# A change to a kernel

A Trainium2 kernel in raw Bass. Each change is traced through the code before it is run; then its result is given, and at the end why.

## The inputs

From the reference program:

~~~python
kernel_name = 'mk_xattn_ffn_d1_seqx_r8_f024b9'
~~~

The reference program's inputs, by name, type and shape:

~~~text
x: float32 [8, 256, 256]
ctx_512: float32 [8, 64, 64]
L0_xattn_Wq: float32 [256, 256]
L0_xattn_Wkv_expand: float32 [512, 64]
L0_xattn_Wout: float32 [256, 256]
L0_ffn_w1: float32 [1024, 256]
L0_ffn_g1: float32 [256]
L0_ffn_w2: float32 [1024, 256]
L0_ffn_g2: float32 [256]
L0_ffn_w3: float32 [256, 1024]
L0_ffn_g3: float32 [1024]
~~~

## The kernel

This version passes the check below. Parts that the changes do not touch are left out, as marked.

~~~python
import concourse.bass as bass
from concourse import mybir
from contextlib import ExitStack
fp32 = mybir.dt.float32
bf16 = mybir.dt.bfloat16
i16 = mybir.dt.int16
ALU = mybir.AluOpType
ACT = mybir.ActivationFunctionType
AX = mybir.AxisListType
P = 128
ROUND = 1.5 * 2.0 ** 23
INT_BIAS = 0x4080
MASKED = -1.0e36
CLIP = 1e-4
def need(engine, semaphore, value):
    if isinstance(value, int) and value <= 0:
        return
    engine.wait_ge(semaphore, value)
def build_program(nc, x_d, xT_d, ctxT_d, wqT_d, wkvT_d, woutT_d, w1T_d, g1_d, w2T_d, g2_d, w3T_d, g3_d, out_d):
    B, S, D = x_d.shape
    L, _, _, SK = ctxT_d.shape
    H = g3_d.shape[0]
    NH = 16
    HD = D // NH
    TB = S // P
    DC = D // P
    HC = H // P
    HPC = NH // DC
    PR = HPC // 2
    BD = TB * D
    NT = B * TB
    WN = H * D // P
    BLK = WN // P
    stack = ExitStack()
    with stack:
        def sb(name, shape, dt=fp32):
            return stack.enter_context(nc.sbuf_tensor(name, shape, dt))
        def bank(name, columns=512):
            return stack.enter_context(nc.psum_tensor(name, [P, columns], fp32))
        def sem(name):
            return stack.enter_context(nc.semaphore(name))
        x_sb = sb("x_sb", [P, NT * D])
        xT = sb("xT", [P, B, DC, S])
        w_in = sb("w_in", [P, 3 * WN])
        g12 = sb("g12", [P, 2, D])
        g3b = sb("g3b", [P, H])
        ident = sb("ident", [P, P])
        ident_h = sb("ident_h", [P, P], bf16)
        ones = sb("ones", [P, P])
# ... lines 50 to 64 stand in the diff
        ln_rstd = sb("ln_rstd", [P, NT])
        neg_half = sb("neg_half", [P, NT])
        ln_eps = sb("ln_eps", [P, NT])
        qT = sb("qT", [P, DC, S])
        row_max = sb("row_max", [P, TB, NH])
        probs = sb("probs", [P, TB, NH * SK])
        half_sum = sb("half_sum", [P, TB, NH, SK // 2])
        row_sum = sb("row_sum", [P, TB, NH])
        recip = sb("recip", [P, TB, NH])
        recip_w = sb("recip_w", [P, TB, D])
        probsT = sb("probsT", [P, 2 * PR, S])
        recipT = sb("recipT", [P, DC, S])
        attnT = sb("attnT", [P, DC, S])
# ... lines 78 to 85 left out
        wT = sb("wT", [P, 3 * WN], bf16)
        wide = bank("wide", 2048)
        bank4, bank5, bank6, bank7 = bank("bank4"), bank("bank5"), bank("bank6"), bank("bank7")
        halves = (bank6, bank7)
        down_banks, hT_banks = (bank4, bank7), (bank5, bank6)
        x0_in, x12_in, x_in, wq_ld, ctx_ld, wkv_ld, wout_ld, g_ld = map(sem, (
            "x0_in", "x12_in", "x_in", "wq_ld", "ctx_ld", "wkv_ld", "wout_ld", "g_ld"))
        xT0_in, xT12_in, xT_in = sem("xT0_in"), sem("xT12_in"), sem("xT_in")
# ... lines 94 to 107 stand in the diff
        abs_done, wsum_done, ws_ready, small_ready, inv_step, inv_ready = map(sem, (
            "abs_done", "wsum_done", "ws_ready", "small_ready", "inv_step", "inv_ready"))
        ln_in, ln_out, ath_steps, ath_ready = map(sem, ("ln_in", "ln_out", "ath_steps", "ath_ready"))
        tanh_ready = sem("tanh_ready")
        tern_ready = [sem(f"tern{i}_ready") for i in (1, 2, 3)]
        FIRST = 5
        def from_(b, first):
            return not isinstance(b, int) or b >= first
        def tokens_of(T):
            return FIRST + (T - 1) // 3, (T - 1) % 3
        def live(b):
            return not isinstance(b, int) or b < B
        def u_of(b):
            return u_other if b >= FIRST and (b - FIRST) % 2 == 0 else u
        def u_before(b):
            return b - 1 if b < FIRST else None if b == FIRST else b - 2
        xc = sb("xc", [P, TB, D])
        u = sb("u", [P, TB, 2, D])
        u_max = sb("u_max", [P, 2 * NT])
        fb_bn = sb("fb_bn", [P, TB, 6])
        fb_mv = sb("fb_mv", [P, TB, 2])
# ... lines 129 to 138 left out
        dq_x = sb("dq_x", [P, B * TB * 2])
        root_x = sb("root_x", [P, B * TB * 2])
        round_c = sb("round_c", [P, 2])
        q_x = sb("q_x", [P, TB, 2, D])
        xqT = sb("xqT", [P, B * TB, 2 * DC, P], bf16)
# ... lines 144 to 162 left out
        u_other = xT[:].rearrange("p b c s -> p (b c s)")[:, 0:TB * 2 * D].rearrange("p (t w d) -> p t w d", t=TB, w=2)
        q_last = probs
        hT_last = half_sum[:].rearrange("p t n k -> p (t n k)").bitcast(bf16).rearrange("p (t n k) -> p t n k", t=2, k=P)
        y = sb("y", [P, 2, D])
        b_bn, b_stats, xc_ready, u_ready, b_ve, b_a, u_max_ready = map(sem, (
            "b_bn", "b_stats", "xc_ready", "u_ready", "b_ve", "b_a", "u_max_ready"))
        fbb_ready, mx_ready, rmx_ready, qsx_ready, dqx_ready, rootx_ready, boundx_ready = map(sem, (
            "fbb_ready", "mx_ready", "rmx_ready", "qsx_ready", "dqx_ready", "rootx_ready", "boundx_ready"))
        qx_ready, xT_done, xqT_ready = map(sem, ("qx_ready", "xT_done", "xqT_ready"))
        up1_done, up2_done, gate_ready, hh_ready, sq_ready, c_ready, cm_ready = map(sem, (
            "up1_done", "up2_done", "gate_ready", "hh_ready", "sq_ready", "c_ready", "cm_ready"))
        bound_ready, w_down_ready, ms_ready, r_ready, rmh_ready, qsh_ready, dqh_ready = map(sem, (
            "bound_ready", "w_down_ready", "ms_ready", "r_ready", "rmh_ready", "qsh_ready", "dqh_ready"))
        qh_ready, hT_done, hT_ready, down_done, y_ready = map(sem, (
            "qh_ready", "hT_done", "hT_ready", "down_done", "y_ready"))
        stored = (sem("stored_even"), sem("stored_odd"))
        last_c_ready = sem("last_c_ready")
        hT_in = (sem("hT_in_even"), sem("hT_in_odd"))
        cast_ready, ql_ready, lastT_done, lastT_ready = map(sem, (
            "cast_ready", "ql_ready", "lastT_done", "lastT_ready"))
        LAST = NT - 2
# ... lines 184 to 194 left out
        def tile_cols(b, t, n=D):
            return bass.ds(b * BD + t * D, n)
        with nc.Block() as block:
            @block.sync
            def _(sp):
                def load_x(b0, n):
                    return sp.dma_start(
                        x_sb[:, b0 * BD:(b0 + n) * BD].rearrange("p (n d) -> p n d", d=D),
# ... lines 203 to 212 left out
                load_x(3, B - 3).then_inc(x_in, 16)
# ... lines 214 to 216 left out
                load_xT(3, B - 3).then_inc(xT_in, 16)
# ... lines 218 to 220 left out
                def store(T, t):
                    need(sp, y_ready, T + 1)
                    sp.dma_start(out_d.rearrange("b s d -> (b s) d")[bass.ds(T * P, P), :],
# ... lines 224 to 233 left out
                for t in range(TB):
                    sp.wait_ge(stored[t], 16 * B)
            @block.gpsimd
            def _(pool):
# ... lines 238 to 241 left out
                g.memset(key_half[:], 1.0).then_inc(ones_set, 1)
# ... lines 243 to 249 left out
                g.memset(round_c[:, 1:2], -float(INT_BIAS))
                g.memset(ones[:], 1.0).then_inc(const_set, 1)
# ... lines 252 to 254 left out
                g.affine_select(out=mask_h[:], in_=mask_h[:], compare_op=ALU.is_ge, fill=MASKED, base=0,
                                pattern=[[0, 2 * DC], [-1, SK]], channel_multiplier=1).then_inc(const_set, 1)
                g.affine_select(out=head_of[:], in_=head_of[:], compare_op=ALU.is_ge, fill=0.0, base=0,
                                pattern=[[-HD, HPC]], channel_multiplier=1).then_inc(ones_set, 1)
                g.affine_select(out=key_half[:, 0:1], in_=key_half[:, 0:1], compare_op=ALU.is_ge, fill=0.0,
                                base=SK - 1, pattern=[[0, 1]], channel_multiplier=-1)
                g.affine_select(out=key_half[:, 1:2], in_=key_half[:, 1:2], compare_op=ALU.is_ge, fill=0.0,
                                base=-SK, pattern=[[0, 1]], channel_multiplier=1)
                pool.wait_ge(ones_set, 5)
                g.affine_select(out=head_of[:], in_=head_of[:], compare_op=ALU.is_ge, fill=0.0, base=HD - 1,
                                pattern=[[HD, HPC]], channel_multiplier=-1).then_inc(const_set, 1)
                def row_scales(wave, b, n):
                    cols = slice(b * TB, (b + n) * TB)
                    pool.wait_ge(stats_done, b + n)
                    g.tensor_tensor(out=ln_ve[:, cols], in0=ln_mv[:, cols, 1], in1=ln_eps[:, cols],
                                    op=ALU.add).then_inc(ve_done, 1)
# ... lines 271 to 298 stand in the diff
                    instruction.then_inc(ath_steps, 1)
                    pool.wait_ge(ath_steps, ath_step[0])
                sq, poly, log, diff = (w_tmp[:, n, :] for n in range(4))
                def log_inputs():
                    pool.wait_ge(ws_ready, 1)
                    step(g.tensor_scalar(w_ln[:, 0, :], w_s[:], 1.0, None, ALU.add))
                    g.tensor_scalar(w_ln[:, 1, :], w_s[:], -1.0, 1.0, ALU.mult, ALU.add).then_inc(ln_in, 1)
                    step(g.tensor_tensor(out=sq, in0=w_s[:], in1=w_s[:], op=ALU.mult))
                def series(terms):
                    for n in terms:
                        if n == 11:
                            step(g.tensor_scalar(poly, sq, 2.0 / 13, 2.0 / 11, ALU.mult, ALU.add))
                            continue
                        step(g.tensor_tensor(out=poly, in0=poly, in1=sq, op=ALU.mult))
                        step(g.tensor_scalar(poly, poly, 2.0 / n, None, ALU.add))
                        if n == 1:
                            step(g.tensor_tensor(out=poly, in0=poly, in1=w_s[:], op=ALU.mult))
# ... lines 316 to 318 left out
                def log_branch():
                    pool.wait_ge(ln_out, 1)
                    pool.wait_ge(small_ready, 1)
                    step(g.tensor_tensor(out=log, in0=w_ln[:, 0, :], in1=w_ln[:, 1, :], op=ALU.subtract))
                    step(g.tensor_tensor(out=diff, in0=poly, in1=log, op=ALU.subtract))
                    step(g.tensor_tensor(out=diff, in0=diff, in1=w_small[:], op=ALU.mult))
                    step(g.tensor_tensor(out=diff, in0=log, in1=diff, op=ALU.add))
                    g.tensor_scalar(w_ath[:], diff, 0.5 / 127, None, ALU.mult).then_inc(ath_ready, 1)
                    pool.wait_ge(ath_ready, 1)
                    g.tensor_scalar(w_down[:], w_ath[:, 2:3], CLIP / 127, None, ALU.mult).then_inc(w_down_ready, 1)
                    g.tensor_scalar(w_least[:], w_ath[:, 2:3], CLIP, None, ALU.mult).then_inc(w_down_ready, 1)
                def half_sums(b):
                    for t in range(TB):
                        need(pool, sums_ready, TB * (b - 1) + t + 1)
                        need(pool, probs_ready, 2 * b + t + 1)
                        e = probs[:, t, :].rearrange("p (n h k) -> p n h k", h=2, k=SK // 2)
                        g.tensor_tensor(out=half_sum[:, t, :, :], in0=e[:, :, 0, :], in1=e[:, :, 1, :],
                                        op=ALU.add).then_inc(half_ready, 1)
                def factor(b):
                    need(pool, b_stats, b + 1)
                    g.tensor_tensor(out=fb_ve[:], in0=fb_mv[:, :, 1], in1=one_eps[:], op=ALU.mult).then_inc(b_ve, 1)
# ... lines 340 to 342 left out
                    g.tensor_tensor(out=fb_a[:, bass.ds(b * TB, TB)], in0=fb_ve[:], in1=neg_half[:, 0:TB],
                                    op=ALU.pow).then_inc(b_a, 1)
                    need(pool, b_a, b + 1)
                    g.tensor_tensor(out=fb_bound[:], in0=fb_a[:, bass.ds(b * TB, TB)], in1=over_clip[:],
                                    op=ALU.mult).then_inc(fbb_ready, 1)
                def token_scale(b):
# ... lines 349 to 351 left out
                    for t in range(TB):
                        last = g.tensor_scalar(qs_x[:, t, :], rm_x[:, t, :], 127.0, fb_bound[:, t:t + 1], ALU.mult, ALU.min)
                    last.then_inc(qsx_ready, 1)
                def scaled_tile(b, t):
                    need(pool, xc_ready, b + 1)
                    if u_before(b) is not None:
                        need(pool, qx_ready, 2 * u_before(b) + t + 1)
                    g.tensor_tensor(out=u_of(b)[:, t, :, :], in0=xc[:, t, :].unsqueeze(1).to_broadcast([P, 2, D]),
                                    in1=g12[:], op=ALU.mult).then_inc(u_ready, 1)
# ... lines 361 to 375 stand in the diff
                        scaled(j - 2)
                    if j == 2:
                        series((11, 9, 7, 5))
                    if j == 3:
                        series((3, 1))
                    if j == 4:
                        log_branch()
                    if live(j + 1):
                        half_sums(j + 1)
                def gained(T, t):
                    need(pool, hh_ready, T + 1)
                    need(pool, qh_ready, min(T - 1, LAST))
                    g.tensor_tensor(out=c_h[:, t, :], in0=hh[:, t, :], in1=g3b[:], op=ALU.mult).then_inc(c_ready, 1)
                def scales(T, t, b):
# ... lines 390 to 397 left out
                    g.tensor_tensor(out=bound_h[:, t, :], in0=r_h[:, now].to_broadcast([P, 2]), in1=bound_x[:, T, :],
                                    op=ALU.mult).then_inc(bound_ready, 1)
                def slot(T, t, b):
# ... lines 401 to 405 left out
                    if T > 0 and a < B:
                        if step_ < 2:
                            scaled_tile(a, step_)
                        else:
                            if a > FIRST:
                                factor(a)
                            token_scale(a)
                half_sums(0)
# ... lines 414 to 428 stand in the diff
            def _(pe):
                def transpose(out, in_, n=P):
                    return nc.tensor.matmul(out, in_, ident[0:n, 0:n], is_transpose=True, start=True, stop=True)
                pe.wait_ge(ident_set, 1)
                def values_of(b, bank_):
                    for n in range(2):
                        last = nc.tensor.matmul(bank_[:, n * D:(n + 1) * D], ctxT[:, b + n, :, :],
                                                wkvT[:, D:2 * D], start=True, stop=True)
                    last.then_inc(v_done, 1)
                def query(b):
                    need(pe, rT_ready, b - 2)
                    for oc in range(DC):
                        for kc in range(DC):
                            last = nc.tensor.matmul(bank5[:, oc * S:(oc + 1) * S], wqT[:, kc, oc * P:(oc + 1) * P],
                                                    xT[:].rearrange("p b c s -> p (b c s)")[:, bass.ds((b * DC + kc) * S, S)], start=(kc == 0), stop=(kc == DC - 1))
                    last.then_inc(q_done, 1)
                def mask(b):
                    need(pe, shifted, 2 * b)
                    for r in range(PR):
                        nc.tensor.matmul(wide[:, r * 512:r * 512 + 2 * P], ident_h[:], mask_h[:],
# ... lines 449 to 461 stand in the diff
                    need(pe, probs_ready, 2 * b + t + 1)
                    for g in range(2):
                        need(pe, pT_ready, 4 * b + 2 * t + g - 1)
                        for i in range(PR):
                            n = g * PR + i
                            last = transpose(halves[g][:, i * P:(i + 1) * P], probs[:, t, n * P:(n + 1) * P])
# ... lines 468 to 479 stand in the diff
                    need(pe, recip_wide, b + 1)
                    if live(b + 2):
                        need(pe, qT_ready, b + 3)
                    for c in range(DC):
                        for t in range(TB):
                            last = transpose(bank5[:, c * S + t * P:c * S + (t + 1) * P], recip_w[:, t, c * P:(c + 1) * P])
                    last.then_inc(rT_done, 1)
                def project(b):
                    need(pe, attnT_ready, b + 1)
                    for t in range(TB):
                        for c in range(DC):
                            last = nc.tensor.matmul(bank4[:, t * D:(t + 1) * D], attnT[:, c, t * P:(t + 1) * P],
                                                    woutT[:, c, :], start=(c == 0), stop=(c == DC - 1))
                    last.then_inc(wo_done, 1)
                def keep_warm(n):
                    for _ in range(n):
                        nc.tensor.matmul(wide[:, 1536:1536 + P], ones[:], ones[:], start=True, stop=True)
                pe.wait_ge(const_set, 1)
                keep_warm(8)
                pe.wait_ge(wq_ld, 16)
                for kc in range(DC):
                    last = nc.tensor.matmul(bank7[:, 0:D], ones[:], wqT[:, kc, :], start=(kc == 0), stop=(kc == DC - 1))
                last.then_inc(wq_summed, 1)
                pe.wait_ge(ctx_ld, 16)
                pe.wait_ge(wkv_ld, 16)
                for c in range(DC):
                    last = nc.tensor.matmul(wide[:, (2 + c) * 512:(3 + c) * 512], wkvT[:, c * P:(c + 1) * P],
                                            ctxT[:, :, 0, :], start=True, stop=True)
                last.then_inc(kT_done, 1)
# ... lines 509 to 519 stand in the diff
                values_of(2, bank7)
                pe.wait_ge(v_set, 1)
                values_of(4, bank4)
                mask(1)
                def transposed(bank_, q, n):
                    return nc.tensor.matmul(bank_[:].bitcast(bf16)[:, n * P:(n + 1) * P], low_half(q), ident_h[:],
                                            is_transpose=True, start=True, stop=True)
                def tokens_T(b, bank_):
                    need(pe, xqT_ready, b)
                    for t in range(TB):
                        need(pe, qx_ready, 2 * b + t + 1)
                        for w in range(2):
                            for c in range(DC):
                                last = transposed(bank_, q_x[:, t, w, c * P:(c + 1) * P], (t * 2 + w) * DC + c)
                    last.then_inc(xT_done, 1)
                def weight_sum():
                    need(pe, bank4_free, 1)
                    pe.wait_ge(abs_done, 3)
                    nc.tensor.matmul(bank4[:, 0:3], ones[:], abs_sum[:], start=True, stop=True).then_inc(wsum_done, 1)
                def iteration(j):
                    if live(j + 1):
                        scores(j + 1)
                    if j == 0:
                        pe.wait_ge(v_set, 2)
# ... lines 544 to 546 left out
                    if from_(j, 1):
                        project(j - 1)
                    if from_(j, 3):
# ... lines 550 to 552 left out
                    if j == 0:
                        pe.wait_ge(v_set, 4)
                    if from_(j, 3):
                        need(pe, xqT_ready, j - 2)
                    if live(j + 2):
                        query(j + 2)
                    if live(j + 2):
# ... lines 560 to 570 left out
                for j in range(2, B - 1):
# ... lines 572 to 574 left out
                def xqT_cols(T, n):
                    return xqT[:].rearrange("p t n k -> p (t n k)")[:, bass.ds((T * 2 * DC + n) * P, P)]
                def up(T, t, b, w):
# ... lines 578 to 582 left out
                    w_cols = wT[:, w * WN:(w + 1) * WN].rearrange("p (c h) -> p c h", c=DC)
                    for n in range(H // 512):
                        for c in range(DC):
                            last = nc.tensor.matmul(wide[:, (w * 2 + n) * 512:(w * 2 + n + 1) * 512],
                                                    xqT_cols(T, w * DC + c), w_cols[:, c, n * 512:(n + 1) * 512],
                                                    start=(c == 0), stop=(c == DC - 1))
                    last.then_inc((up1_done, up2_done)[w], 1)
                def last_hidden_T(T, t):
                    need(pe, ql_ready, T + 1 - LAST)
                    for n in range(HC):
                        last = transposed(hT_banks[t], q_last[:, t, n * P:(n + 1) * P], n)
                    last.then_inc(lastT_done, 1)
                def down(T, t):
# ... lines 596 to 599 left out
                    if T == 0:
                        need(pe, bank4_free, B)
                    need(pe, y_ready, T - 1)
                    for n in range(HC):
                        last = nc.tensor.matmul(down_banks[t][:, 0:D], (hT if T < LAST else hT_last)[:, t, n, :],
                                                wT[:, 2 * WN + n * D:2 * WN + (n + 1) * D],
                                                start=(n == 0), stop=(n == HC - 1))
                    last.then_inc(down_done, 1)
                def slot(T, t, b):
# ... lines 609 to 620 left out
                    if step_ == 1 and a - 1 < B:
                        tokens_T(a - 1, hT_banks[a % 2])
                probs_T(7, 0)
                need(pe, shifted, 2 * B)
# ... lines 625 to 636 left out
            def _(act):
                a = nc.scalar
                def query_copy(b):
                    need(act, q_done, b + 1)
                    need(act, scores_done, b)
                    a.copy(qT[:].rearrange("p c s -> p (c s)"), bank5[:]).then_inc(qT_ready, 1)
                def probs_T_copy(b, t):
                    for g in range(2):
                        need(act, pT_done, 4 * b + 2 * t + g + 1)
                        a.copy(probsT[:, g * PR:(g + 1) * PR, t * P:(t + 1) * P],
                               halves[g][:].rearrange("p (n s) -> p n s", s=P)).then_inc(pT_ready, 1)
                def recip_widen(b):
                    need(act, recip_ready, b + 1)
                    a.copy(recip_w[:].rearrange("p t (n d) -> p (t n) d", d=HD),
                           recip[:].rearrange("p t n -> p (t n)").unsqueeze(2).to_broadcast(
                               [P, TB * NH, HD])).then_inc(recip_wide, 1)
                def recip_T_copy(b):
                    need(act, rT_done, b + 1)
                    a.copy(recipT[:].rearrange("p c s -> p (c s)"), bank5[:]).then_inc(rT_ready, 1)
                def exponentials(b, t):
                    need(act, shifted, 2 * b + t + 1)
                    a.activation(probs[:, t, :], probs[:, t, :], ACT.Exp,
                                 scale=ln_rstd[:, bass.ds(2 * b + t, 1)]).then_inc(probs_ready, 1)
                def abs_sums(i):
                    a.activation(wT[:, bass.ds(i * WN, WN)], w_in[:, bass.ds(i * WN, WN)], ACT.Abs,
                                 accum_out=abs_sum[:, bass.ds(i, 1)]).then_inc(abs_done, 1)
                def weight_sums(i):
                    act.wait_ge(w_ld[i], 16)
                    abs_sums(i)
                def weight_tanh(i):
                    a.activation(tern[i], w_in[:, bass.ds(i * WN, WN)], ACT.Tanh,
                                 scale=w_inv[:, bass.ds(i, 1)]).then_inc(tanh_ready, 1)
# ... lines 669 to 679 stand in the diff
                act.wait_ge(rstd_done, 1)
                exponentials(0, 0)
                values_copy(2, bank7)
                exponentials(0, 1)
                values_copy(4, bank4)
                def quantise(b):
                    need(act, u_ready, 2 * b + 2)
                    need(act, qsx_ready, b + 1)
                    need(act, xT_done, b)
                    for t in range(TB):
                        for w in range(2):
                            last = a.activation(q_x[:, t, w, :], u_of(b)[:, t, w, :], ACT.Identity,
                                                scale=qs_x[:, t, w:w + 1], bias=round_c[:, 0:1])
                        last.then_inc(qx_ready, 1)
                def tokens_T_copy(b, bank_):
                    need(act, xT_done, b + 1)
                    n = TB * 2 * DC * P
                    a.activation(xqT[:].rearrange("p t n k -> p (t n k)")[:, bass.ds(b * n, n)], bank_[:].bitcast(i16),
                                 ACT.Identity, bias=round_c[:, 1:2]).then_inc(xqT_ready, 1)
                def iteration(j):
                    if from_(j, 2):
                        recip_T_copy(j - 1)
                    if j < 5:
                        weight_tanh(j - 2)
                    if from_(j, 3):
# ... lines 705 to 707 left out
                    if from_(j, 3):
# ... lines 709 to 711 left out
                    query_copy(j + 2)
# ... lines 713 to 721 left out
                query_copy(2)
                recip_T_copy(0)
                weight_sums(1)
                recip_widen(1)
                probs_T_copy(1, 0)
                weight_sums(2)
                exponentials(2, 0)
                exponentials(2, 1)
                query_copy(3)
                probs_T_copy(1, 1)
# ... lines 732 to 745 stand in the diff
                def silu(T, t, b):
                    need(act, up1_done, T + 1)
                    need(act, dqx_ready, b + 1)
                    a.activation(gate[:, t, :], wide[:, 0:H], ACT.Silu,
                                 scale=dq_x[:, bass.ds(2 * T, 1)]).then_inc(gate_ready, 1)
                def square(T, t, b):
                    need(act, hh_ready, T + 1)
                    need(act, rootx_ready, b + 1)
                    a.activation(sq_junk[:, t, :], hh[:, t, :], ACT.Square, scale=root_x[:, bass.ds(2 * T + 1, 1)],
                                 accum_out=sum_sq[:, t:t + 1]).then_inc(sq_ready, 1)
                def quantise_hidden(T, t):
                    need(act, qsh_ready, T + 1)
                    need(act, hT_in[t], 16 * (T // 2))
                    a.activation(q_h[:, t, :], c_h[:, t, :], ACT.Copy, scale=qs_h[:, t:t + 1]).then_inc(qh_ready, 1)
# ... lines 760 to 763 left out
                def slot(T, t, b):
# ... lines 765 to 773 left out
                    if step_ == 0 and a - 1 < B:
                        quantise(a - 1)
                    if step_ == 1 and a - 1 < B:
# ... lines 777 to 795 left out
            def _(dve):
                v = nc.vector
                def measure(b):
                    for t in range(TB):
                        v.bn_stats(ln_bn[:, TB * b + t, :], x_sb[:, tile_cols(b, t)]).then_inc(bn_done, 1)
                    need(dve, bn_done, 2 * b + 2)
                def aggregate(b):
                    for t in range(TB):
                        last = v.bn_aggr(ln_mv[:, TB * b + t, :], ln_bn[:, TB * b + t, :])
                    last.then_inc(stats_done, 1)
                def by_head(ap, t):
                    return ap[:].rearrange("p (r t n k) -> p r t n k", r=PR, t=TB, k=SK)[:, :, t, :, :]
                def by_pair(ap):
                    return ap.rearrange("p (r n) -> p r n", r=PR)
                def maximum(b, t):
                    need(dve, scores_done, b + 1)
                    v.tensor_reduce(out=by_pair(row_max[:, t, :]), in_=by_head(wide, t), op=ALU.max,
                                    axis=AX.X).then_inc(max_ready, 1)
                def shift(b, t):
                    need(dve, max_ready, 2 * b + t + 1)
                    need(dve, pT_done, 4 * b - 2 + 2 * t if not isinstance(b, int) or b else 0)
                    v.tensor_tensor(probs[:, t, :].rearrange("p (r n k) -> p r n k", r=PR, k=SK), by_head(wide, t),
                                    by_pair(row_max[:, t, :]).unsqueeze(3).to_broadcast([P, PR, 2 * DC, SK]),
                                    ALU.subtract).then_inc(shifted, 1)
                def sums(b):
                    for t in range(TB):
                        need(dve, half_ready, TB * b + t + 1)
# ... lines 823 to 825 left out
                    need(dve, recip_wide, b)
                    v.reciprocal(recip[:], row_sum[:]).then_inc(recip_ready, 1)
                def divide(b):
                    need(dve, pv_done, b + 1)
                    need(dve, rT_ready, b + 1)
                    v.tensor_tensor(attnT[:].rearrange("p c s -> p (c s)"), bank4[:],
                                    recipT[:].rearrange("p c s -> p (c s)"), ALU.mult).then_inc(attnT_ready, 1)
                def residual(b):
                    need(dve, wo_done, b + 1)
                    cols = bass.ds(b * BD, BD)
                    v.tensor_tensor(x_sb[:, cols], bank4[:], x_sb[:, cols], ALU.add).then_inc(bank4_free, 1)
                dve.wait_ge(ident_set, 1)
                v.tensor_copy(ident_h[:], ident[:]).then_inc(cast_set, 1)
# ... lines 839 to 860 stand in the diff
                    need(dve, b_bn, 2 * b + 2)
                def aggregate_sum(b):
                    for t in range(TB):
                        last = v.bn_aggr(fb_mv[:, t, :], fb_bn[:, t, :])
                    last.then_inc(b_stats, 1)
                def centre(b):
                    need(dve, b_stats, b + 1)
                    for t in range(TB):
                        last = v.tensor_scalar(xc[:, t, :], x_sb[:, tile_cols(b, t)], fb_mv[:, t, 0:1], None,
                                               ALU.subtract)
                    last.then_inc(xc_ready, 1)
                def token_max(b):
                    need(dve, u_ready, 2 * b + 2)
                    v.tensor_reduce(out=u_max[:, bass.ds(b * 2 * TB, 2 * TB)].rearrange("p (t w) -> p t w", w=2), in_=u_of(b)[:, :, :, :],
                                    op=ALU.max, axis=AX.X, apply_absolute_value=True).then_inc(u_max_ready, 1)
                def token_recip(b):
                    need(dve, u_max_ready, b + 1)
                    need(dve, qsx_ready, b)
                    v.reciprocal(rm_x[:].rearrange("p t w -> p (t w)"),
                                 u_max[:, bass.ds(b * 2 * TB, 2 * TB)]).then_inc(rmx_ready, 1)
                def dequant(b, n):
# ... lines 882 to 884 left out
                    v.tensor_tensor(m_x[:, tiles, :], u_max[:, cols].rearrange("p (t w) -> p t w", w=2),
                                    fb_a[:, tiles].unsqueeze(2).to_broadcast([P, n * TB, 2]), ALU.mult).then_inc(mx_ready, n)
                    dve.wait_ge(mx_ready, b + n)
                    v.scalar_tensor_tensor(out=dq_x[:, cols].rearrange("p (t w) -> p t w", w=2), in0=m_x[:, tiles, :],
                                           scalar=CLIP, in1=w_ath[:, 0:2].unsqueeze(1).to_broadcast([P, n * TB, 2]),
                                           op0=ALU.max, op1=ALU.mult).then_inc(dqx_ready, n)
                    dve.wait_ge(dqx_ready, b + n)
                    v.tensor_scalar(root_x[:, cols], dq_x[:, cols], float(H) ** -0.5, None,
                                    ALU.mult).then_inc(rootx_ready, n)
                    v.tensor_scalar(bound_x[:, tiles, 0], dq_x[:, cols].rearrange("p (t w) -> p t w", w=2)[:, :, 1],
                                    127 / CLIP, None, ALU.mult).then_inc(boundx_ready, n)
                    dve.wait_ge(boundx_ready, 2 * b + n)
                    v.tensor_scalar(bound_x[:, tiles, 1], bound_x[:, tiles, 0], w_down[:], None,
                                    ALU.mult).then_inc(boundx_ready, n)
                def iteration(j):
                    front = from_(j, 2)
                    sums(j)
                    if from_(j, 1):
# ... lines 903 to 907 left out
                    if from_(j, 1):
# ... lines 909 to 911 left out
                        weight_scales()
                    if from_(j, 1):
                        measure_sum(j - 1)
                    if front:
                        token_max(j - 2)
                    if j == B - 2:
                        divide(j)
                    elif from_(j, 1):
# ... lines 920 to 926 stand in the diff
                    dve.wait_ge(wsum_done, 1)
                    v.tensor_scalar(w_s[:], bank4[:, 0:3], 1.0 / (H * D), None, ALU.mult).then_inc(ws_ready, 1)
                    dve.wait_ge(ws_ready, 1)
                    v.tensor_scalar(w_small[:], w_s[:], 0.25, None, ALU.is_lt).then_inc(small_ready, 1)
                    v.tensor_scalar(w_inv[:], w_s[:], 1e-8, None, ALU.add).then_inc(inv_step, 1)
                    dve.wait_ge(inv_step, 1)
                    v.reciprocal(w_inv[:], w_inv[:]).then_inc(inv_ready, 1)
                dve.wait_ge(x_in, 16)
                for b in (3, 4):
                    measure(b)
                    aggregate(b)
# ... lines 938 to 942 left out
                for b in range(5, B):
                    measure(b)
                    aggregate(b)
                for j in range(1, B - 2):
# ... lines 947 to 950 left out
                def gated(T, t):
                    need(dve, gate_ready, T + 1)
                    need(dve, up2_done, T + 1)
                    v.tensor_tensor(hh[:, t, :], gate[:, t, :], wide[:, H:2 * H], ALU.mult).then_inc(hh_ready, 1)
                def gained(T, t):
                    need(dve, hh_ready, T + 1)
                    need(dve, qh_ready, T - 1)
                    v.tensor_tensor(c_h[:, t, :], hh[:, t, :], g3b[:], ALU.mult).then_inc(last_c_ready, 1)
# ... lines 959 to 963 left out
                def quantise_last(T, t):
                    need(dve, qsh_ready, T + 1)
                    v.tensor_scalar(q_last[:, t, :], c_h[:, t, :], qs_h[:, t:t + 1], ROUND + INT_BIAS, ALU.mult,
# ... lines 967 to 977 left out
                def hidden_scale(T, t):
# ... lines 979 to 982 left out
                    v.tensor_scalar(qs_h[:, one], rm_h[:, one], 127.0, bound_h[:, t, 0:1], ALU.mult, ALU.min).then_inc(qsh_ready, 1)
                def hidden_worth(T, t):
                    one = slice(t, t + 1)
                    need(dve, y_ready, T - 3)
                    v.tensor_scalar(dq_h[:, T % 4:T % 4 + 1], c_max[:, one], bound_h[:, t, 1:2], w_least[:], ALU.mult,
                                    ALU.max).then_inc(dqh_ready, 1)
                def finish(T, t, b):
# ... lines 990 to 992 left out
                    v.scalar_tensor_tensor(out=y[:, t, :], in0=down_banks[t][:, 0:D], scalar=dq_h[:, T % 4:T % 4 + 1],
                                           in1=x_sb[:, bass.ds(T * D, D)], op0=ALU.mult,
                                           op1=ALU.add).then_inc(y_ready, 1)
                def slot(T, t, b):
# ... lines 997 to 1012 left out
                    if step_ == 2 and a < B:
                        token_max(a)
                        token_recip(a)
                    if step_ == 0 and FIRST + 1 < a < B:
# ... lines 1017 to 1025 left out
                    if step_ == 0 and FIRST + 1 < a < B:
                        need(dve, fbb_ready, a)
                        aggregate_sum(a)
                    if step_ == 0 and FIRST < a < B:
                        centre(a)
                    if step_ == 1 and a - 1 in (5, 7):
                        dequant(a - 2, 2)
                    if T == 1:
                        residual(7)
                sums(7)
                residual(6)
                gated(0, 0)
                need(dve, bank4_free, FIRST + 2)
                measure_sum(FIRST + 1)
                need(dve, fbb_ready, FIRST + 1)
                aggregate_sum(FIRST + 1)
                divide(7)
                schedule(slot)
def _layouts(x, ctx, wq, wkv, wout, w1, g1, w2, g2, w3, g3):
    import numpy as np
    def chunks(w):
        return w.T.reshape(w.shape[1] // P, P, w.shape[0]).transpose(1, 0, 2)
    def by_pair(w):
        return w.reshape(*w.shape[:-1], 4, 2, 32).swapaxes(-2, -3).reshape(w.shape)
    D = x.shape[2]
    wkvT = wkv.T
    return {
        "x": x,
        "xT": x.reshape(x.shape[0], x.shape[1], D // P, P).transpose(3, 0, 2, 1),
        "ctxT": np.repeat(ctx.transpose(2, 0, 1)[:, :, None, :], 2, axis=2),
        "wqT": by_pair(chunks(wq)),
        "wkvT": np.concatenate([by_pair(wkvT[:, :D]), wkvT[:, D:]], axis=1),
# ... lines 1058 to 1078 left out
~~~

## The check

Each version is built for the chip and then run in the instruction-level simulator with its race detector on. The run must end, and the outputs must be finite and agree with the reference within bounds. A version can fail by a data race, a semaphore race, a deadlock, NaN or inf, wrong values, a read of memory that it has not written, or a refusal by the build. The simulator fills memory that was never written with NaN and refuses most reads of bytes that still belong to an earlier tile.

## Change 1, to the kernel above

~~~diff
--- before.py
+++ after.py
@@ -50,15 +50,14 @@
         mask_h = sb("mask_h", [P, 2 * DC, SK], bf16)
         head_of = sb("head_of", [P, HPC])
         half_of = sb("half_of", [P, 2])
+        key_scale = sb("key_scale", [P, 2])
         key_half = sb("key_half", [P, 2])
         wqT = sb("wqT", [P, DC, D])
         woutT = sb("woutT", [P, DC, D])
         wkvT = sb("wkvT", [L, 2 * D])
         ctxT = sb("ctxT", [L, B, 2, SK])
-        kT = sb("kT", [P, DC, B * SK])
-        v_all = sb("v_all", [P, B, D])
-        k_pair = sb("k_pair", [P, DC, 2, SK])
-        v_pair = sb("v_pair", [P, 2 * PR, 2, HD])
+        k_pair = sb("k_pair", [P, DC, B, 2, SK])
+        v_pair = sb("v_pair", [P, B, 2 * PR, 2, HD])
         ln_bn = sb("ln_bn", [P, NT, 6])
         ln_mv = sb("ln_mv", [P, NT, 2])
         ln_ve = sb("ln_ve", [P, NT])
@@ -94,14 +93,15 @@
         w_ld = [sem(f"w{i}_ld") for i in (1, 2, 3)]
         ones_set, const_set, ident_set, cast_set = map(sem, (
             "ones_set", "const_set", "ident_set", "cast_set"))
-        wq_summed, wq_centred, kT_done, kT_set, v_done, v_set = map(sem, (
-            "wq_summed", "wq_centred", "kT_done", "kT_set", "v_done", "v_set"))
+        wq_summed, wq_centred, kT_done, k_set, v_done, v_set = map(sem, (
+            "wq_summed", "wq_centred", "kT_done", "k_set", "v_done", "v_set"))
         bn_done, stats_done, ve_done, rstd_done = map(sem, (
             "bn_done", "stats_done", "ve_done", "rstd_done"))
-        q_done, qT_ready, kp_ready, vp_ready = map(sem, ("q_done", "qT_ready", "kp_ready", "vp_ready"))
+        q_done, qT_ready = map(sem, ("q_done", "qT_ready"))
         scores_done, max_ready, shifted, probs_ready, sums_ready, recip_ready = map(sem, (
             "scores_done", "max_ready", "shifted", "probs_ready", "sums_ready", "recip_ready"))
-        recip_wide, half_of_set, half_ready = sem("recip_wide"), sem("half_of_set"), sem("half_ready")
+        recip_wide, half_of_set, key_scale_set, half_ready = map(sem, (
+            "recip_wide", "half_of_set", "key_scale_set", "half_ready"))
         pT_done, pT_ready, pv_done, rT_done, rT_ready, attnT_ready = map(sem, (
             "pT_done", "pT_ready", "pv_done", "rT_done", "rT_ready", "attnT_ready"))
         wo_done, bank4_free = sem("wo_done"), sem("bank4_free")
@@ -271,28 +271,9 @@
                     pool.wait_ge(ve_done, wave)
                     g.tensor_tensor(out=ln_rstd[:, cols], in0=ln_ve[:, cols], in1=neg_half[:, cols],
                                     op=ALU.pow).then_inc(rstd_done, 1)
-                def keys(b):
-                    need(pool, scores_done, b)
-                    g.tensor_tensor(
-                        out=k_pair[:], in0=kT[:, :, bass.ds(b * SK, SK)].unsqueeze(2).to_broadcast([P, DC, 2, SK]),
-                        in1=half_of[:].unsqueeze(1).unsqueeze(3).to_broadcast([P, DC, 2, SK]),
-                        op=ALU.mult).then_inc(kp_ready, 1)
-                def values(b):
-                    need(pool, pv_done, b)
-                    v = v_all[:].rearrange("p b d -> p (b d)")[:, bass.ds(b * D, D)]
-                    g.tensor_tensor(
-                        out=v_pair[:], in0=v.rearrange("p (n h d) -> p n h d", h=2, d=HD),
-                        in1=key_half[:].unsqueeze(1).unsqueeze(3).to_broadcast([P, 2 * PR, 2, HD]),
-                        op=ALU.mult).then_inc(vp_ready, 1)
                 pool.wait_ge(const_set, 3)
                 row_scales(1, 0, 1)
-                pool.wait_ge(kT_set, 2)
-                pool.wait_ge(half_of_set, 1)
-                keys(0)
                 row_scales(2, 1, 2)
-                keys(1)
-                pool.wait_ge(v_set, 1)
-                values(0)
                 ath_step = [0]
                 def step(instruction):
                     ath_step[0] += 1
@@ -361,15 +342,18 @@
                 def scaled(b):
                     for t in range(TB):
                         scaled_tile(b, t)
+                def pool_centre(b):
+                    need(pool, b_stats, b + 1)
+                    for t in range(TB):
+                        last = g.tensor_scalar(xc[:, t, :], x_sb[:, tile_cols(b, t)], fb_mv[:, t, 0:1], None,
+                                               ALU.subtract)
+                    last.then_inc(xc_ready, 1)
                 def iteration(j):
                     if from_(j, 3):
                         token_scale(j - 3)
-                    if from_(j, 1):
-                        values(j)
                     if from_(j, 2):
                         factor(j - 2)
-                    if live(j + 2):
-                        keys(j + 2)
+                        pool_centre(j - 2)
                     if 0 <= j - 4 < 3:
                         ternary(j - 4)
                     if from_(j, 2):
@@ -414,15 +398,14 @@
                 row_scales(3, 3, 2)
                 iteration(0)
                 row_scales(4, 5, B - 5)
-                pool.wait_ge(v_set, 4)
                 pool.wait_ge(g_ld, 48)
                 iteration(1)
                 log_inputs()
                 for j in range(2, B - 1):
                     iteration(j)
                 token_scale(4)
-                values(7)
                 factor(5)
+                pool_centre(5)
                 slot(0, 0, 0)
                 schedule(slot)
             @block.tensor
@@ -449,13 +432,12 @@
                                          start=True, stop=True)
                 def scores(b):
                     need(pe, qT_ready, b + 1)
-                    need(pe, kp_ready, b + 1)
                     for t in range(TB):
                         for c in range(DC):
                             for r in range(PR):
                                 rows, at = slice(32 * r, 32 * r + 32), r * 512 + (t * DC + c) * P
                                 last = nc.tensor.matmul(wide[:, at:at + P], qT[rows, c, t * P:(t + 1) * P],
-                                                        k_pair[rows, c, :, :], start=(t == 1), stop=True,
+                                                        k_pair[rows, c, b, :, :], start=(t == 1), stop=True,
                                                         skip_group_check=True)
                     last.then_inc(scores_done, 1)
                 def probs_T(b, t):
@@ -468,12 +450,12 @@
                         last.then_inc(pT_done, 1)
                 def weigh(b):
                     need(pe, pT_ready, 4 * b + 4)
-                    need(pe, vp_ready, b + 1)
+                    need(pe, v_set, min(b // 2 + 1, 4))
                     need(pe, bank4_free, b)
                     for c in range(DC):
                         for r in range(PR):
                             last = nc.tensor.matmul(bank4[32 * r:32 * r + 32, c * S:(c + 1) * S],
-                                                    v_pair[:, c * PR + r, :, :], probsT[:, c * PR + r, :],
+                                                    v_pair[:, b, c * PR + r, :, :], probsT[:, c * PR + r, :],
                                                     start=True, stop=True)
                     last.then_inc(pv_done, 1)
                 def recip_T(b):
@@ -509,11 +491,12 @@
                 pe.wait_ge(xT0_in, 16)
                 pe.wait_ge(wq_centred, 1)
                 query(0)
-                pe.wait_ge(kT_set, 2)
+                pe.wait_ge(k_set, 2)
                 pe.wait_ge(cast_set, 1)
                 pe.wait_ge(const_set, 3)
                 mask(0)
                 scores(0)
+                pe.wait_ge(k_set, 4)
                 pe.wait_ge(xT12_in, 16)
                 query(1)
                 values_of(0, bank4)
@@ -669,11 +652,24 @@
                 act.dma_start(wqT[:], wqT_d).then_inc(wq_ld, 16)
                 act.dma_start(wkvT[:], wkvT_d).then_inc(wkv_ld, 16)
                 act.wait_ge(kT_done, 1)
-                a.activation(kT[:, 1, :], wide[:, 1536:2048], ACT.Copy, scale=float(HD) ** -0.5).then_inc(kT_set, 1)
+                act.wait_ge(key_scale_set, 1)
+                def keys_copy(b, n):
+                    for h in range(2):
+                        last = a.activation(k_pair[:, 1, b:b + n, h, :],
+                                            wide[:, 1536 + b * SK:1536 + (b + n) * SK].rearrange("p (b k) -> p b k", k=SK),
+                                            ACT.Copy, scale=key_scale[:, h:h + 1])
+                    last.then_inc(k_set, 1)
                 def values_copy(b, bank_):
                     act.wait_ge(v_done, b // 2 + 1)
-                    a.copy(v_all[:, b:b + 2, :].rearrange("p b d -> p (b d)"), bank_[:]).then_inc(v_set, 1)
+                    for h in range(2):
+                        last = a.activation(v_pair[:, b:b + 2, :, h, :].rearrange("p b n d -> p (b n) d"),
+                                            bank_[:].rearrange("p (n h d) -> p n h d", h=2, d=HD)[:, :, h, :],
+                                            ACT.Copy, scale=key_half[:, h:h + 1])
+                    last.then_inc(v_set, 1)
+                keys_copy(0, 2)
                 query_copy(0)
+                keys_copy(2, B - 2)
+                act.wait_ge(const_set, 3)
                 query_copy(1)
                 values_copy(0, bank4)
                 act.wait_ge(const_set, 3)
@@ -732,14 +728,14 @@
                 recip_T_copy(1)
                 act.wait_ge(ln_in, 1)
                 a.activation(w_ln[:], w_ln[:], ACT.Ln).then_inc(ln_out, 1)
+                act.wait_ge(inv_ready, 1)
+                weight_tanh(0)
                 recip_widen(2)
                 probs_T_copy(2, 0)
-                act.wait_ge(inv_ready, 1)
-                weight_tanh(0)
                 act.wait_ge(rstd_done, 4)
                 exponentials(3, 0)
+                query_copy(4)
                 exponentials(3, 1)
-                query_copy(4)
                 probs_T_copy(2, 1)
                 for j in range(3, B - 2):
                     iteration(j)
@@ -839,22 +835,33 @@
                 dve.wait_ge(const_set, 3)
                 v.tensor_reduce(out=half_of[:], in_=head_of[:].rearrange("p (r h) -> p h r", h=2), op=ALU.add,
                                 axis=AX.X).then_inc(half_of_set, 1)
+                dve.wait_ge(half_of_set, 1)
+                v.tensor_scalar(key_scale[:], half_of[:], float(HD) ** -0.5, None, ALU.mult).then_inc(key_scale_set, 1)
                 dve.wait_ge(wq_summed, 1)
                 v.scalar_tensor_tensor(out=wqT[:], in0=bank7[:, 0:D].unsqueeze(1).to_broadcast([P, DC, D]),
                                        scalar=-1.0 / D, in1=wqT[:], op0=ALU.mult, op1=ALU.add).then_inc(wq_centred, 1)
                 dve.wait_ge(kT_done, 1)
-                v.tensor_scalar(kT[:, 0, :], wide[:, 1024:1536], float(HD) ** -0.5, None, ALU.mult).then_inc(kT_set, 1)
+                dve.wait_ge(key_scale_set, 1)
+                def keys(b, n):
+                    for h in range(2):
+                        last = v.tensor_scalar(k_pair[:, 0, b:b + n, h, :],
+                                               wide[:, 1024 + b * SK:1024 + (b + n) * SK].rearrange("p (b k) -> p b k", k=SK),
+                                               key_scale[:, h:h + 1], None, ALU.mult)
+                    last.then_inc(k_set, 1)
+                keys(0, 2)
                 dve.wait_ge(x0_in, 16)
                 measure(0)
                 aggregate(0)
+                keys(2, B - 2)
                 dve.wait_ge(x12_in, 16)
-                for b in (1, 2):
-                    measure(b)
-                    aggregate(b)
+                measure(1)
                 maximum(0, 0)
                 maximum(0, 1)
                 shift(0, 0)
                 shift(0, 1)
+                aggregate(1)
+                measure(2)
+                aggregate(2)
                 def measure_sum(b):
                     for t in range(TB):
                         v.bn_stats(fb_bn[:, t, :], x_sb[:, tile_cols(b, t)]).then_inc(b_bn, 1)
@@ -920,7 +927,6 @@
                         need(dve, b_bn, 2)
                     if from_(j, 1):
                         aggregate_sum(j - 1)
-                        centre(j - 1)
                     if front:
                         token_recip(j - 2)
                 def weight_scales():
~~~

### Trace

Step 1. The hunks, in order.
- Buffers: `kT` and `v_all` go; `k_pair` becomes [P, DC, B, 2, SK], `v_pair` [P, B, 2*PR, 2, HD]; `key_scale` is new.
- Semaphores: `kT_set` becomes `k_set`; `kp_ready` and `vp_ready` go; `key_scale_set` is new.
- Pool: `keys` and `values` go, with their waits on `scores_done`, `pv_done`, `kT_set`, `half_of_set`, `v_set`; `pool_centre` is added on `xc`, `fb_mv`, `xc_ready`.
- PE: `scores` loses `kp_ready` and indexes `b`; `weigh` waits on `v_set`; the prologue waits `k_set` 2, then 4 after `scores(0)`.
- ACT: `keys_copy` twice; `values_copy` writes `v_pair` scaled by `key_half`; `weight_tanh(0)` and `query_copy(4)` move.
- DVE: `key_scale`, `keys` twice, `measure`/`aggregate` reordered, `centre(j - 1)` leaves `iteration`.

Step 2. Shapes first. `by_head` splits a 512-column bank of `wide` into t=2, n=2*DC and k=SK, and `P` columns hold 2*SK. So SK=64, DC=2, and the calls on batch 7 give B=8. `bank5` holds DC*S = 512 columns, so S=256 and D=256; HPC=8 and PR=4. The key product fills `wide[:, (2 + c) * 512:(3 + c) * 512]`: c=0 is bank 2 (columns 1024–1535), c=1 is bank 3 (1536–2047), 64 columns per batch.

Step 3. New operands. `key_scale[:, h:h + 1]` is a [P,1] fp32 pointer scalar in SBUF, and DVE or ACT reads of PSUM into SBUF are allowed. `key_scale` is written by DVE after `half_of_set`, and ACT waits `key_scale_set`; that name is covered. `key_half` is finished on Pool before the last `head_of` select, whose increment ACT awaits as `const_set` 3. The two `key_half` selects carry no increment of their own. The Trainium skill calls the GpSimd queue strict FIFO, and each core keeps its own partitions, so nothing decisive is visible there.

Step 4. Are all reads of the key product finished before PE reuses banks 2 and 3? Formerly each engine made one copy of all 512 columns and incremented `kT_set` once, so the wait for 2 covered both banks. Now `keys(0, 2)` on DVE reads only 1024–1151 and `keys_copy(0, 2)` on ACT only 1536–1663. The rest, 1152–1535 and 1664–2047, is read by `keys(2, B - 2)` and `keys_copy(2, B - 2)`.

PE runs `query(0)`, `pe.wait_ge(k_set, 2)`, `cast_set`, `const_set`, `mask(0)`, `scores(0)`, and only then `pe.wait_ge(k_set, 4)`. `mask(0)` has `need(pe, shifted, 0)`, which returns without waiting. Its output is `wide[:, r * 512:r * 512 + 2 * P]` for r = 0..3: r=2 writes 1024–1279 and r=3 writes 1536–1791. Columns 1152–1279 and 1664–1791 are the keys of batches 2 and 3, still to be copied. `scores(0)` then writes at `r * 512 + (t * DC + c) * P`, which covers 0–511 of every bank, so the keys of batches 4 to 7 go too.

Step 5. Does some other wait delay `mask(0)` until the later copies are done? On ACT the order is `keys_copy(0, 2)`, `query_copy(0)`, `keys_copy(2, B - 2)`. `query_copy(0)` waits `q_done` 1, which PE posts at the end of `query(0)`. From there PE needs only `k_set` 2 and the set-up semaphores before `mask(0)`. So as ACT begins `query_copy(0)`, PE is free to issue the mask, with `keys_copy(2, 6)` still queued behind that copy.

`scores(0)` waits `qT_ready` 1, which ACT posts immediately before `keys_copy(2, 6)`; that orders it after `query_copy(0)` and not after the key copy. On DVE, `keys(2, 6)` stands behind `dve.wait_ge(x0_in, 16)` and `measure(0)`, and PE waits on neither. Nothing orders these reads with the PE writes.

The skill's PSUM page says a TensorE write and a ScalarE or VectorE access of one bank and quadrant at the same time is a collision that the hardware does not arbitrate. Here even the same bytes are involved. The suspicion stands as a finding.

Step 6. Is `k_set` >= 2 at least unambiguous? DVE increments it twice and ACT twice. If the x load lands early, DVE alone can bring it to 2 before `keys_copy(0, 2)` completes on ACT. That depends on timing: DVE's second increment follows two statistics instructions, while ACT has two short copies. It is a possible semaphore race, behind the certain overlap of step 5.

Step 7. `weigh` waits `v_set` at min(b//2+1, 4): b=0 gives 1, b=2 gives 2, b=7 gives 4. `values_copy` runs on ACT alone, two batches each, so counts and batches agree, and `v_pair` has a slot per batch, which makes the dropped `pv_done` unnecessary. `k_pair` per batch replaces the dropped `scores_done` in the same way.

Step 8. `pool_centre` reads `fb_mv`. In the steady loop, DVE's `token_max(j - 2)` waits `u_ready` 2(j-2)+2, posted after `pool_centre(j - 2)` on Pool, before `aggregate_sum(j - 1)` overwrites `fb_mv`. For j=3 that is `u_ready` 4, so the trip closes.

At the end, Pool runs `factor(5)`, whose last instruction raises `fbb_ready` to 6, and then `pool_centre(5)`. DVE runs `need(dve, fbb_ready, FIRST + 1)`, value 6, then `aggregate_sum(6)`, which writes `fb_mv`. `token_max(5)` comes only at T=3 of the slots. No printed wait places that write after the mean is read by `pool_centre(5)`: a second unordered pair.

`centre(6)` on DVE falls at T=4, after `token_max(5)`, so the `xc_ready` count of 7 keeps its order.

Step 9. The ACT moves: `weight_tanh(0)` keeps `inv_ready` ahead of it, and `query_copy(4)` keeps its `q_done` and `scores_done` waits. The left-out iteration lines cannot settle whether a cycle arises; none appears in the printed ones.

Step 10. Ranking. The earliest fault is in the prologue: `mask(0)` writes banks 2 and 3 while the later key copies are still pending, on any schedule without an order between them. Wrong keys for batches 2 to 7 would be the consequence, the `k_set` ambiguity is conditional, and the `fb_mv` pair comes much later. The forecast is a data race in PSUM.

Verdict before the run: it fails with a data race (chance of passing: 4 in 100).

### Result

The version failed with a semaphore race.

~~~text
SemaphoreRace: PE (I-640) waits for semaphore $121 k_set >= 2, which can be met by DVE (I-2079) (incremented it to 1), Activation (I-1672) (incremented it to 2) and also by Activation (I-1672) (incremented it to 2), Activation (I-1676) (incremented it to 4): on hardware the wait may pass after either.
~~~

## Trying a fix

Step 6 found this: `k_set` >= 2 may be met by DVE's 1 plus Activation's 2, or by Activation alone (I-1672, I-1676). PE needs all 4 before `mask(0)`, which also cures step 5. Step 8's `fb_mv` pair needs DVE to await `xc_ready` 6.

~~~diff
--- before.py
+++ after.py
@@ -492,10 +492,9 @@
                 pe.wait_ge(wq_centred, 1)
                 query(0)
-                pe.wait_ge(k_set, 2)
+                pe.wait_ge(k_set, 4)
                 pe.wait_ge(cast_set, 1)
                 pe.wait_ge(const_set, 3)
                 mask(0)
                 scores(0)
-                pe.wait_ge(k_set, 4)
                 pe.wait_ge(xT12_in, 16)
                 query(1)
@@ -1045,4 +1044,5 @@
                 measure_sum(FIRST + 1)
                 need(dve, fbb_ready, FIRST + 1)
+                need(dve, xc_ready, FIRST + 1)
                 aggregate_sum(FIRST + 1)
                 divide(7)
~~~

Four is the total of `k_set`, so no subset of increments meets the wait, and every key read precedes `mask(0)`. No cycle appears: `query_copy(0)` needs only `query(0)`, issued earlier, and DVE's second `keys` needs only the x load. `pool_centre(5)` needs `b_stats` 6, posted before DVE's new wait. The remaining risk is a fault in left-out lines, such as a wait that the removed `centre` supplied on DVE. Chance of passing: 80 in 100.

The patched version passed the check.

That 4, the sum of all increments, admits one set only follows from the code, and the run reported no race at that wait; it was not run on a chip. Step 6 named "DVE alone", not Activation alone. The patch cures the fault but gives up the overlap of PE's `mask(0)` and `scores(0)` with the later key copies, which in those banks was unsafe. No run tested the `xc_ready` hunk alone. No further place to mend shows in the printed lines.

## Why change 1 failed

The check's rule here, where every increment is 1: an increment that the wait did not count must be ordered after the wait or after the increments it counted. ACT's second follows its first, but neither DVE's first nor PE's wait. Before, `kT_set` had one increment per engine. A chip could be harmed: engines synchronise only through semaphores (the Trainium skill's architecture page), so `scores(0)` could read the `c = 0` half of `k_pair` before DVE wrote it (not run).

The trace in hindsight. Step 6 reached the place and step 10 ranked it wrongly. Step 6 asked only whether "DVE alone can bring it to 2" and treated the answer as dependent on timing. Its count was also off: four statistics instructions stand before DVE's second `keys`, two in `measure(0)` and two in `aggregate(0)`. It did not try ACT alone: `query_copy(0)` needs `q_done`, and nothing there needs DVE's `keys(0, 2)`. The check rejects such a wait without needing the bad order to occur.

PE meets that wait before the overwrite of steps 4 and 5. That this decided which fault was reported is inferred. The overwrite still looks real by the code, and the patched version closes it with the same wait for 4. Step 8's `fb_mv` pair is closed there through `need(dve, xc_ready, FIRST + 1)`. Neither was reported, so no run shows either of them failing.

To carry over. When two or more engines increment one semaphore, list every set of increments that can reach each threshold, each engine alone included. Where every update of the semaphore is an increment of 1, as here, a `>=` wait is sound if each increment it did not count is ordered after the wait or after the increments it counted. An ambiguous wait that stands before a data overlap can be reported first.
